# A change to a kernel

A Trainium2 kernel in Tile for eight cores. Each change is traced through the code before it is run; then its result is given, and at the end why.

## The reference

~~~python
import numpy as np
import jax
import jax.numpy as jnp
def _softmax(x, axis=-1):
    return jax.nn.softmax(x, axis=axis)
def _gelu(x):
    return jax.nn.gelu(x, approximate=True)
def _silu(x):
    return jax.nn.silu(x)
def _sigmoid(x):
    return jax.nn.sigmoid(x)
def _layernorm(x, axis=-1, eps=1e-05):
    m = jnp.mean(x, axis=axis, keepdims=True)
    v = jnp.var(x, axis=axis, keepdims=True)
    return (x - m) / jnp.sqrt(v + eps)
def _scatter_add(tgt, idx, src, axis=0):
    return tgt.at[idx].add(src)
def _segment_sum(src, seg, n):
    return jax.ops.segment_sum(src, seg, n)
kernel_name = 'mk_macaron_d1_jaxref_r4_6227c6'
def setup_float32(seed: int=0):
    np.random.seed(seed)
    _w = jnp.asarray
    def _L0_attn_setup():
        import jax, jax.numpy as jnp
        import numpy as np
        LAMBDA_0 = 1.0
        EPS = 1e-06
        key = jax.random.key(0)
        ks = jax.random.split(key, 5)
        B, T, D, H = (4, 512, 256, 128)
        x = jax.random.normal(ks[0], (B, T, D), dtype=jnp.float32)
        Wq = jax.random.normal(ks[1], (H, D), dtype=jnp.float32) * D ** (-0.5)
        Wk = jax.random.normal(ks[2], (H, D), dtype=jnp.float32) * D ** (-0.5)
        Wv = jax.random.normal(ks[3], (H, D), dtype=jnp.float32) * D ** (-0.5)
        Wo = jax.random.normal(ks[4], (D, H), dtype=jnp.float32) * H ** (-0.5)
        bq = jnp.zeros((H,), jnp.float32)
        bk = jnp.zeros((H,), jnp.float32)
        bv = jnp.zeros((H,), jnp.float32)
        bo = jnp.zeros((D,), jnp.float32)
        return {'x': x, 'Wq': Wq, 'bq': bq, 'Wk': Wk, 'bk': bk, 'Wv': Wv, 'bv': bv, 'Wo': Wo, 'bo': bo}
    _L0_attn_in = _L0_attn_setup()
    def _L0_ffn_setup():
        import jax, jax.numpy as jnp
        import numpy as np
        EMB = 256
        FF = 4 * EMB
        def _ternary(w):
            scale = jnp.maximum(jnp.mean(jnp.abs(w)), 1e-08)
            w_t = jnp.clip(jnp.round(w / scale), -1.0, 1.0)
            return w + jax.lax.stop_gradient(w_t - w)
        key = jax.random.key(0)
        kx, k1, k2, kb1, kb2 = jax.random.split(key, 5)
        x = jax.random.normal(kx, (4, 512, EMB), dtype=jnp.float32)
        lim1 = 1.0 / np.sqrt(EMB)
        lim2 = 1.0 / np.sqrt(FF)
        W1 = jax.random.uniform(k1, (FF, EMB), jnp.float32, -lim1, lim1)
        b1 = jax.random.uniform(kb1, (FF,), jnp.float32, -lim1, lim1)
        W2 = jax.random.uniform(k2, (EMB, FF), jnp.float32, -lim2, lim2)
        b2 = jax.random.uniform(kb2, (EMB,), jnp.float32, -lim2, lim2)
        return {'x': x, 'W1': W1, 'b1': b1, 'W2': W2, 'b2': b2}
    _L0_ffn_in = _L0_ffn_setup()
    _d = {'L0_attn_x': _L0_attn_in['x'], 'L0_attn_Wq': _L0_attn_in['Wq'], 'L0_attn_bq': _L0_attn_in['bq'], 'L0_attn_Wk': _L0_attn_in['Wk'], 'L0_attn_bk': _L0_attn_in['bk'], 'L0_attn_Wv': _L0_attn_in['Wv'], 'L0_attn_bv': _L0_attn_in['bv'], 'L0_attn_Wo': _L0_attn_in['Wo'], 'L0_attn_bo': _L0_attn_in['bo'], 'L0_ffn_W1': _L0_ffn_in['W1'], 'L0_ffn_b1': _L0_ffn_in['b1'], 'L0_ffn_W2': _L0_ffn_in['W2'], 'L0_ffn_b2': _L0_ffn_in['b2']}
    _x0 = _d['L0_attn_x']
    _d['L0_attn_x'] = jax.random.normal(jax.random.fold_in(jax.random.key(0), 1), (8, 1024, 256), dtype=_x0.dtype)
    del _x0
    return _d
def reference_float32(L0_attn_x, L0_attn_Wq, L0_attn_bq, L0_attn_Wk, L0_attn_bk, L0_attn_Wv, L0_attn_bv, L0_attn_Wo, L0_attn_bo, L0_ffn_W1, L0_ffn_b1, L0_ffn_W2, L0_ffn_b2):
    def _L0_attn_ref(x, Wq, bq, Wk, bk, Wv, bv, Wo, bo):
        import jax, jax.numpy as jnp
        import numpy as np
        LAMBDA_0 = 1.0
        EPS = 1e-06
        B, T, D = x.shape
        H = Wq.shape[0]
        Q = jnp.einsum('btd,hd->bth', x, Wq) + bq
        K = jnp.einsum('btd,hd->bth', x, Wk) + bk
        V = jnp.einsum('btd,hd->bth', x, Wv) + bv
        A0 = jnp.broadcast_to(jnp.eye(H, dtype=jnp.float32) / LAMBDA_0, (B, H, H))
        M0 = jnp.zeros((B, H, H), jnp.float32)
        def step(carry, qkv):
            A, M = carry
            q, k, v = qkv
            s_t = jnp.sum(k * q, axis=-1, keepdims=True)
            u = k / (jnp.linalg.norm(k, axis=-1, keepdims=True) + EPS)
            Au = jnp.einsum('bij,bj->bi', A, u)
            denom = 1.0 + jnp.sum(u * Au, axis=-1, keepdims=True)
            A = A - jnp.einsum('bi,bj->bij', Au, Au) / denom[..., None]
            z = Au / denom
            alpha = s_t * z
            M = M + jnp.einsum('bi,bj->bij', v, alpha)
            o = jnp.einsum('bij,bj->bi', M, q)
            return ((A, M), o)
        qkv = (jnp.swapaxes(Q, 0, 1), jnp.swapaxes(K, 0, 1), jnp.swapaxes(V, 0, 1))
        _, O = jax.lax.scan(step, (A0, M0), qkv)
        O = jnp.swapaxes(O, 0, 1)
        return jnp.einsum('bth,dh->btd', O, Wo) + bo
    def _L0_ffn_ref(x, W1, b1, W2, b2):
        import jax, jax.numpy as jnp
        import numpy as np
        EMB = 256
        FF = 4 * EMB
        def _ternary(w):
            scale = jnp.maximum(jnp.mean(jnp.abs(w)), 1e-08)
            w_t = jnp.clip(jnp.round(w / scale), -1.0, 1.0)
            return w + jax.lax.stop_gradient(w_t - w)
        h = jnp.einsum('bsd,fd->bsf', x, _ternary(W1)) + b1
        h = jax.nn.gelu(h, approximate=False)
        out = jnp.einsum('bsf,df->bsd', h, _ternary(W2)) + b2
        return out
    x = L0_attn_x
    x = x + 0.5 * _L0_ffn_ref(_layernorm(x, axis=-1), L0_ffn_W1, L0_ffn_b1, L0_ffn_W2, L0_ffn_b2)
    x = x + _L0_attn_ref(_layernorm(x, axis=-1), L0_attn_Wq, L0_attn_bq, L0_attn_Wk, L0_attn_bk, L0_attn_Wv, L0_attn_bv, L0_attn_Wo, L0_attn_bo)
    x = x + 0.5 * _L0_ffn_ref(_layernorm(x, axis=-1), L0_ffn_W1, L0_ffn_b1, L0_ffn_W2, L0_ffn_b2)
    return x
_drawn_inputs = setup_float32
def setup_float32(seed=0):
    import zlib
    import numpy as np
    out = dict(_drawn_inputs(seed))
    spreads = {'L0_attn_bq': (0.0, 0.1),
     'L0_attn_bk': (0.0, 0.1),
     'L0_attn_bv': (0.0, 0.1),
     'L0_attn_bo': (0.0, 2.0)}
    factors = {'L0_ffn_b1': 8.0, 'L0_ffn_b2': 200.0}
    for name, (base, spread) in spreads.items():
        noise = np.random.default_rng([zlib.crc32(name.encode()), seed]).standard_normal(out[name].shape)
        drawn = base * np.exp(spread * noise) if base else spread * noise
        out[name] = jnp.asarray(drawn.astype(out[name].dtype))
    for name, factor in factors.items():
        out[name] = (out[name] * factor).astype(out[name].dtype)
    return out
def setup_inputs():
    return {k: jnp.asarray(v).astype(jnp.bfloat16) for k, v in setup_float32(0).items()}
def reference(**inputs):
    out = reference_float32(**{k: v.astype(jnp.float32) for k, v in inputs.items()})
    return jax.tree.map(lambda v: v.astype(jnp.bfloat16), out)
~~~

## The kernel

This version passes the check below.

~~~python
from contextlib import nullcontext
import numpy as np
import concourse.bass as bass
import concourse.tile as tile
from concourse import mybir
from concourse.libnrt import PhysicalAddress, get_dma_mask_from_physical, logical_to_physical_core_id
F32, BF16, F16, U16 = mybir.dt.float32, mybir.dt.bfloat16, mybir.dt.float16, mybir.dt.uint16
ALU = mybir.AluOpType
ACTF = mybir.ActivationFunctionType
AX = mybir.AxisListType
P = 128
T = 1024
D = 256
H = 128
FF = 1024
NCH = T // P
LEVELS = (64, 32)
LEAF = 32
REP = 4
ITS_R1 = 7
ITS_LV = 5
N_LEAF = 18
PREFIX_KAPPA = {0: 1 + 3 * P, 1: 1 + 7 * P}
def input_shard_spec():
    return {"L0_attn_x": (("core_a", "core_b", "hbm"), None, None)}
def newton_coeffs(kappa, its):
    l = 1.0 / kappa
    out = []
    for k in range(its):
        c = float(np.float16(1 + l))
        hi = c * c / 4
        lo = min(l * (c - l), c - 1)
        s = 1.0 / hi
        l = lo / hi
        if k == its - 1:
            s *= 2.0 / (1 + l)
        out.append((s, c))
    return out
def richardson_steps(kappa, n):
    th, de = (kappa + 1) / 2, (kappa - 1) / 2
    roots = [th + de * np.cos((2 * i + 1) * np.pi / (2 * n)) for i in range(n)]
    order = [max(roots)]
    roots.remove(order[0])
    while roots:
        nxt = max(roots, key=lambda r: sum(np.log(abs(r - q)) for q in order))
        order.append(nxt)
        roots.remove(nxt)
    return [float(1.0 / r) for r in order]
def level_scale(b):
    return float(np.float16(1.0 / (1 + b)))
def const_tables():
    p = np.arange(P)[:, None]
    f = np.arange(P)[None, :]
    cols = {}
    parts = []
    def add(name, arr):
        arr = np.asarray(arr, np.float32).reshape(P, -1)
        cols[name] = (sum(a.shape[1] for a in parts), arr.shape[1])
        parts.append(arr)
    add("ident", p == f)
    add("flip", p + f == P - 1)
    for b in LEVELS:
        pb, fb = p // b, f // b
        same = pb == fb
        add(f"early{b}", np.stack([same & (pb % 2 == 0), same & (pb % 2 == 1)], 1) * level_scale(b))
        sib = (pb // 2 == fb // 2) & (pb != fb)
        add(f"sib{b}", np.stack([sib & (pb % 2 == 0), sib & (pb % 2 == 1)], 1))
    add("leafdiag", (p // LEAF) == (f // LEAF))
    g = np.arange(LEAF)[None, :]
    add("leafeye", (p % LEAF) == g)
    add("leafmask", np.stack([(p % LEAF) < g, (p % LEAF) > g], 1))
    add("causal", np.stack([p <= f, (P - 1 - p) <= f], 1))
    return np.concatenate(parts, 1), cols
def kernel(tc, ins, outs):
    nc = tc.nc
    PE, V, A, G, SY = nc.tensor, nc.vector, nc.scalar, nc.gpsimd, nc.sync
    x_in = ins["L0_attn_x"]
    out = outs[0]
    table_np, cols = const_tables()
    r1c = {g: newton_coeffs(PREFIX_KAPPA[g], ITS_R1) for g in (0, 1)}
    lvc = {b: newton_coeffs(1 + b, ITS_LV) for b in LEVELS}
    newton = {"neg": -1.0}
    for g in (0, 1):
        newton["x1", g] = r1c[g][0][0] * r1c[g][0][1] / PREFIX_KAPPA[g]
        for k in range(1, ITS_R1):
            newton["r1", g, k] = -r1c[g][k][1]
    for b in LEVELS:
        newton["x0", b] = level_scale(b)
        for k in range(ITS_LV):
            newton["lv", b, k] = -lvc[b][k][1]
    table = nc.inline_tensor(table_np.astype(np.float16), name="tables")
    with (
        tc.sbuf_pool(name="const", bufs=1) as cst,
        tc.sbuf_pool(name="res", bufs=1) as res,
        tc.sbuf_pool(name="work", bufs=2) as wk,
        tc.sbuf_pool(name="small", bufs=4) as sm,
        tc.psum_pool(name="ps", bufs=1) as ps,
    ):
        def behind(ins):
            return nullcontext() if ins is None else tc.issue_after(ins)
        def psum(tag, bufs, shape, dt=F32):
            return ps.tile(shape, dt, tag=tag, bufs=bufs, name=tag)
        turn = [0]
        def ps_up(shape=(P, 512), dt=F32):
            turn[0] ^= 1
            return psum(f"up{turn[0]}", 1, list(shape), dt)
        def ps_dn():
            return psum("dn", 1, [P, 2, D])
        def ps_tr(dt, n=1024):
            return psum("tr", 1, [P, n], dt)
        def ps_at(g, shape, dt=F32):
            return psum(f"at{g}", 2, shape, dt)
        with tc.block(schedule_with_timeline_sim=True):
            x_bf = cst.tile([P, NCH, D], BF16, name="x_bf")
            xv = x_in.rearrange("b (n p) d -> p (b n) d", p=P)
            w1 = cst.tile([P, 8, D], BF16, name="w1")
            w2 = cst.tile([P, 2, FF], BF16, name="w2")
            tab = cst.tile([P, table_np.shape[1]], F16, name="tab")
            SY.dma_start(out=x_bf[:, 0:4, :], in_=xv[:, 0:4, :])
            A.dma_start(out=w1[:], in_=ins["L0_ffn_W1"].rearrange("(j p) d -> p j d", p=P))
            brow = cst.tile([9, P], BF16, name="brow")
            SY.dma_start(out=brow[0:8, :], in_=ins["L0_ffn_b1"].rearrange("(j p) -> j p", p=P))
            SY.dma_start(out=brow[8:9, :], in_=ins["L0_attn_bq"][None, :])
            SY.dma_start(out=w2[:], in_=ins["L0_ffn_W2"].rearrange("(k p) f -> p k f", p=P))
            SY.dma_start(out=x_bf[:, 4:8, :], in_=xv[:, 4:8, :])
            b2o = cst.tile([1, 2 * D], BF16, name="b2o")
            SY.dma_start(out=b2o[:, 0:D], in_=ins["L0_ffn_b2"][None, :])
            SY.dma_start(out=b2o[:, D:2 * D], in_=ins["L0_attn_bo"][None, :])
            SY.dma_start(out=tab[:], in_=table[:])
            wqkv = cst.tile([P, 3, D], BF16, name="wqkv")
            for i, n in enumerate(("Wq", "Wk", "Wv")):
                SY.dma_start(out=wqkv[:, i, :], in_=ins["L0_attn_" + n][:, :])
            wo = cst.tile([P, 2, H], BF16, name="wo")
            SY.dma_start(out=wo[:], in_=ins["L0_attn_Wo"].rearrange("(k p) h -> p k h", p=P))
            bqkv = cst.tile([1, 3 * H], BF16, name="bqkv")
            for i, n in enumerate(("bq", "bk", "bv")):
                SY.dma_start(out=bqkv[:, i * H:(i + 1) * H], in_=ins["L0_attn_" + n][None, :])
            def tb(name):
                o, n = cols[name]
                return tab[:, o:o + n]
            id16 = tb("ident")
            idb = cst.tile([P, P], BF16, name="idb")
            G.memset(idb[:], 1.0)
            G.affine_select(idb[:], idb[:], [[-1, P]], ALU.is_equal, 0.0, base=0, channel_multiplier=1)
            flipb = cst.tile([P, P], BF16, name="flipb")
            G.memset(flipb[:], 1.0)
            G.affine_select(flipb[:], flipb[:], [[1, P]], ALU.is_equal, 0.0, base=-(P - 1), channel_multiplier=1)
            ones_row = cst.tile([1, P], BF16, name="ones_row")
            V.memset(ones_row[:], 1.0)
            ones_sq = cst.tile([P, P], F32, name="ones_sq")
            V.memset(ones_sq[:], 1.0)
            ones_bf = cst.tile([P, P], BF16, name="ones_bf")
            V.memset(ones_bf[:], 1.0)
            expn = cst.tile([P, 4], F32, name="expn")
            V.memset(expn[:], -0.5)
            exph = cst.tile([P, 4], F32, name="exph")
            V.memset(exph[:], 0.5)
            warm = cst.tile([P, 1], F32, name="warm")
            A.activation(warm[:], ones_sq[:, 0:1], ACTF.Gelu)
            keys = list(newton)
            ident_all = cst.tile([P, len(keys), P], F16, name="ident_all")
            scaled_np = np.eye(P)[:, None, :] * np.array([newton[k] for k in keys])[None, :, None]
            SY.dma_start(out=ident_all[:], in_=nc.inline_tensor(scaled_np.astype(np.float16), name="scaled_ident")[:])
            ident_c = {k: ident_all[:, i, :] for i, k in enumerate(keys)}
            def threshold(part, n, nm):
                tot = ps_up()
                PE.matmul(tot[:, 0:2], lhsT=ones_sq[:], rhs=part[:], start=True, stop=True)
                th = sm.tile([P, 2], F32, name=f"th_{nm}")
                V.tensor_reduce(th[:, 1:2], tot[:, 0:2], axis=AX.X, op=ALU.add)
                V.tensor_scalar(th[:, 0:1], th[:, 1:2], 1.0 / n, 1e-8, ALU.mult, ALU.max)
                return th[:, 0:1]
            def ternary(dst, src, th):
                neg = wk.tile([P, dst.shape[1], dst.shape[2]], BF16, name="neg")
                V.tensor_scalar(neg[:], src, -2.0, th, ALU.mult, ALU.is_gt)
                V.tensor_scalar(dst, src, 2.0, th, ALU.mult, ALU.is_gt)
                return V.tensor_tensor(dst, dst, neg[:], ALU.subtract).ins
            def ln_stats(src):
                stats = []
                pool_last = None
                for q in range(2):
                    mv = sm.tile([P, 2, 2], F32, name="mv")
                    for i in range(2):
                        st = sm.tile([P, 6], F32, name="bnst")
                        V.bn_stats(st[:], src[:, 2 * q + i, :])
                        last = V.bn_aggr(mv[:, i, :], st[:])
                    rstd = sm.tile([P, 2], F32, name="rstd")
                    with behind(pool_last):
                        G.tensor_scalar(rstd[:], mv[:, :, 1], 1e-5, 1.0, ALU.add, ALU.mult)
                        pool_last = G.tensor_tensor(rstd[:], rstd[:], expn[:, 0:2], ALU.pow).ins
                    stats.append((mv, rstd))
                return stats, last.ins, pool_last
            def ln_apply(src, stats, dst):
                for q, (mv, rstd) in enumerate(stats):
                    nmr = sm.tile([P, 1], F32, name="nmr")
                    V.scalar_tensor_tensor(nmr[:], mv[:, 1, 0:1], -1.0, rstd[:, 1:2], ALU.mult, ALU.mult)
                    last = V.tensor_scalar(dst[:, 2 * q, :], src[:, 2 * q, :], mv[:, 0, 0:1], rstd[:, 0:1], ALU.subtract, ALU.mult)
                    A.activation(dst[:, 2 * q + 1, :], src[:, 2 * q + 1, :], ACTF.Identity, bias=nmr[:], scale=rstd[:, 1:2])
                return last.ins
            def layernorm(src, dst):
                stats, _, last = ln_stats(src)
                ln_apply(src, stats, dst)
                return last
            def transpose_tokens(src, banks, flip_odd=False):
                dst = wk.tile([P, 2, 512], BF16, name="xnT")
                for k in range(2):
                    pt = banks[k]([P, 512], BF16)
                    for i in range(4):
                        PE.transpose(pt[:, i * P:(i + 1) * P], src[:, i, k * P:(k + 1) * P], flipb[:] if flip_odd and i % 2 else idb[:])
                    (V.tensor_copy if k else A.copy)(dst[:, k, :], pt[:])
                return dst
            bank_tr = lambda sh, dt: psum("tr", 1, sh, dt)
            bank_dn = lambda sh, dt: psum("dn", 1, sh, dt)
            bank_up = ps_up
            bank_up1 = lambda sh, dt: psum("up1", 1, sh, dt)
            bank_up0 = lambda sh, dt: psum("up0", 1, sh, dt)
            bank_at = [lambda sh, dt, g=g: ps_at(g, sh, dt) for g in (0, 1)]
            x1 = res.tile([P, NCH, D], F32, name="x1")
            x2 = x1
            xn0 = wk.tile([P, 4, D], BF16, name="xn")
            st0, last_v, last_g = ln_stats(x_bf[:, 0:4, :])
            w1t = cst.tile([P, 2, FF], BF16, name="w1t")
            pw1 = []
            for q in range(2):
                pt = ps_at(0, [P, 1024], BF16)
                for jj in range(4):
                    j = 4 * q + jj
                    for k in range(2):
                        last_t = PE.transpose(pt[:, k * 512 + jj * P:k * 512 + (jj + 1) * P], w1[:, j, k * P:(k + 1) * P], idb[:]).ins
                pw1.append(pt[:].rearrange("p (k f) -> p k f", k=2))
            part1 = sm.tile([P, 2], F32, name="part_w1")
            scr = wk.tile([P, 8, 512], BF16, name="hT")
            A.activation(scr[:, 0:2, :].rearrange("p a b -> p (a b)"), w1[:, 0:4, :].rearrange("p a b -> p (a b)"), ACTF.Abs, accum_out=part1[:, 0:1])
            with behind(last_v):
                last_v = V.tensor_reduce(part1[:, 1:2], w1[:, 4:8, :], axis=AX.XY, op=ALU.add, apply_absolute_value=True).ins
            with behind(last_v):
                last_v = ln_apply(x_bf[:, 0:4, :], st0, xn0)
            with behind(last_v), behind(last_t):
                th1 = threshold(part1, FF * D, "w1")
                last_v = ternary(w1t[:, :, 0:256], pw1[0][:, :, 0:256], th1)
            xnT0 = transpose_tokens(xn0, (bank_tr, bank_dn))
            absw = wk.tile([P, 8, 512], BF16, name="hT")
            absf = absw[:].rearrange("p a b -> p (a b)")
            w2f = w2[:].rearrange("p a b -> p (a b)")
            for q in range(1, 4):
                if q == 2:
                    with behind(last_v):
                        for h in (slice(0, 1024), slice(1024, 2048)):
                            last_v = V.tensor_scalar(absf[:, h].bitcast(U16), w2f[:, h].bitcast(U16), 0x7FFF, None, ALU.bitwise_and).ins
                with behind(last_v):
                    last_v = ternary(w1t[:, :, q * 256:(q + 1) * 256], pw1[q // 2][:, :, q % 2 * 256:(q % 2 + 1) * 256], th1)
            pt = ps_tr(BF16)
            PE.transpose(pt[:, 0:9], brow[:], idb[0:9, 0:9])
            bcol = cst.tile([P, 9], F32, name="bcol")
            V.tensor_copy(bcol[:], pt[:, 0:9])
            w2t = cst.tile([P, 8, D], BF16, name="w2t")
            def transpose_w2():
                for q in range(2):
                    pt = ps_at(1, [P, 1024], BF16)
                    for jj in range(4):
                        for k in range(2):
                            j = q * 4 + jj
                            PE.transpose(pt[:, (jj * 2 + k) * P:(jj * 2 + k + 1) * P], w2[:, k, j * P:(j + 1) * P], idb[:])
                    A.copy(w2t[:, q * 4:q * 4 + 4, :].rearrange("p a b -> p (a b)"), pt[:])
            def ternary_w2():
                tot = psum("dn", 1, [P, 512])
                for q in range(4):
                    PE.matmul(tot[:], lhsT=ones_bf[:], rhs=absf[:, q * 512:(q + 1) * 512], start=(q == 0), stop=(q == 3))
                th = sm.tile([P, 2], F32, name="th_w2")
                A.activation(absw[:, 0, :], tot[:], ACTF.Copy, accum_out=th[:, 1:2])
                V.tensor_scalar(th[:, 0:1], th[:, 1:2], 1.0 / (FF * D), 1e-8, ALU.mult, ALU.max)
                for q in range(2):
                    w = w2t[:, q * 4:q * 4 + 4, :]
                    ternary(w, w, th[:, 0:1])
            wqkvt = cst.tile([P, 2, 3 * H], BF16, name="wqkvt")
            wot = cst.tile([P, D], BF16, name="wot")
            def late_setup():
                pt = ps_tr(BF16)
                for k in range(2):
                    for i in range(3):
                        PE.transpose(pt[:, (k * 3 + i) * P:(k * 3 + i + 1) * P], wqkv[:, i, k * P:(k + 1) * P], idb[:])
                for k in range(2):
                    PE.transpose(pt[:, (6 + k) * P:(7 + k) * P], wo[:, k, :], idb[:])
                V.tensor_copy(wqkvt[:].rearrange("p a b -> p (a b)"), pt[:, 0:768])
                A.copy(wot[:], pt[:, 768:1024])
            def ffn_in(src, hf, banks):
                xn = wk.tile([P, 4, D], BF16, name="xn")
                last = layernorm(src[:, 4 * hf:4 * hf + 4, :], xn)
                return transpose_tokens(xn, banks), last
            def ffn_up(xnT, hT, js=range(8), banks=None):
                for j in js:
                    pu = banks[j % len(banks)]([P, 512], F32) if banks else ps_up()
                    for k in range(2):
                        mm = PE.matmul(pu[:], lhsT=w1t[:, k, j * P:(j + 1) * P], rhs=xnT[:, k, :], start=(k == 0), stop=(k == 1))
                    A.activation(hT[:, j, :], pu[:], ACTF.Gelu, bias=bcol[:, j:j + 1])
                return mm.ins
            def ffn_down(hT, piece, bank, src, dst):
                t, n = piece
                pd = bank([P, n, D], F32)
                for ii in range(n):
                    i = (t + ii) % 4
                    PE.matmul(pd[:, ii, :], lhsT=ones_row[:], rhs=b2o[:, 0:D], start=True, stop=False)
                    for j in range(8):
                        PE.matmul(pd[:, ii, :], lhsT=hT[:, j, i * P:(i + 1) * P], rhs=w2t[:, j, :], start=False, stop=(j == 7))
                V.scalar_tensor_tensor(dst, pd[:], 0.5, src[:, t:t + n, :], ALU.mult, ALU.add)
            uT = res.tile([P, NCH, P], F16, name="uT")
            u = res.tile([P, NCH, H], F16, name="u")
            vs = res.tile([P, NCH, H], BF16, name="vs")
            qT = res.tile([P, NCH, P], BF16, name="qT")
            wz = res.tile([P, NCH, H], F16, name="wz")
            def project(pr):
                bank = bank_at[1 if pr else 0]
                cs = (2 * pr, 2 * pr + 1)
                sl = slice(2 * pr, 2 * pr + 2)
                mv = sm.tile([P, 2, 2], F32, name="mv")
                for i in range(2):
                    st = sm.tile([P, 6], F32, name="bnst")
                    V.bn_stats(st[:], x1[:, cs[i], :])
                    V.bn_aggr(mv[:, i, :], st[:])
                rstd = sm.tile([P, 2], F32, name="rstd")
                G.tensor_scalar(rstd[:], mv[:, :, 1], 1e-5, 1.0, ALU.add, ALU.mult)
                G.tensor_tensor(rstd[:], rstd[:], expn[:, 0:2], ALU.pow)
                xb = wk.tile([P, 2, D], BF16, name="xb")
                for i in range(2):
                    V.tensor_scalar(xb[:, i, :], x1[:, cs[i], :], mv[:, i, 0:1], rstd[:, i:i + 1], ALU.subtract, ALU.mult)
                pt = bank_tr([P, 2, 2 * P], BF16)
                for i in range(2):
                    for k in range(2):
                        PE.transpose(pt[:, k, i * P:(i + 1) * P], xb[:, i, k * P:(k + 1) * P], flipb[:] if i else idb[:])
                xT = wk.tile([P, 2, 2 * P], BF16, name="xT")
                A.copy(xT[:], pt[:])
                ss = sm.tile([P, 2], F32, name="ss")
                sv = sm.tile([P, 2], F32, name="sv")
                qkv = wk.tile([P, 2, 3 * H], F32, name="qkv")
                junk = wk.tile([P, H], F32, name="junk")
                for i in range(2):
                    pk = (bank_up if pr == 3 else bank)([P, 3 * H], F32)
                    PE.matmul(pk[:], lhsT=ones_row[:], rhs=bqkv[:], start=True, stop=False)
                    for k in range(2):
                        PE.matmul(pk[:], lhsT=xT[:, k, i * P:(i + 1) * P], rhs=wqkvt[:, k, :], start=False, stop=(k == 1))
                    if pr < 2:
                        V.tensor_copy(qkv[:, i, :], pk[:])
                        V.scalar_tensor_tensor(junk[:], qkv[:, i, H:2 * H], 1.0, qkv[:, i, H:2 * H], ALU.mult, ALU.mult, accum_out=ss[:, i:i + 1])
                    else:
                        A.activation(junk[:], pk[:, H:2 * H], ACTF.Square, accum_out=ss[:, i:i + 1])
                        A.copy(qkv[:, i, :], pk[:])
                rn = sm.tile([P, 2], F32, name="rn")
                G.tensor_tensor(rn[:], ss[:], exph[:, 0:2], ALU.pow)
                V.tensor_scalar(rn[:], rn[:], 1e-6, None, ALU.add)
                V.reciprocal(rn[:], rn[:])
                A.activation(u[:, cs[0], :], qkv[:, 0, H:2 * H], ACTF.Copy, scale=rn[:, 0:1])
                V.tensor_scalar(u[:, cs[1], :], qkv[:, 1, H:2 * H], rn[:, 1:2], None, ALU.mult)
                pt = bank([P, 2, P], F16)
                for i in range(2):
                    PE.transpose(pt[:, i, :], u[:, cs[i], :], id16)
                V.tensor_copy(uT[:, sl, :], pt[:])
                qb = wk.tile([P, 2, H], BF16, name="qb")
                A.copy(qb[:], qkv[:, :, 0:H])
                pt = bank([P, 2, P], BF16)
                for i in range(2):
                    PE.transpose(pt[:, i, :], qb[:, i, :], flipb[:] if i else idb[:])
                A.copy(qT[:, sl, :], pt[:])
                for i, c in enumerate(cs):
                    V.scalar_tensor_tensor(junk[:], qkv[:, i, 0:H], 1.0, qkv[:, i, H:2 * H], ALU.mult, ALU.mult, accum_out=sv[:, i:i + 1])
                    G.tensor_scalar(vs[:, c, :], qkv[:, i, 2 * H:3 * H], sv[:, i:i + 1], 0.0, ALU.mult, ALU.add)
            def heat(g, dst, src):
                if g == 0:
                    PE.matmul(dst, lhsT=id16, rhs=src, start=True, stop=True, skip_group_check=True)
            def solve(g):
                cs = range(4 * g, 4 * g + 4)
                sl = slice(4 * g, 4 * g + 4)
                mats = [c for c in cs if c > 0]
                m0 = len(mats)
                def idc(key, n):
                    return ident_c[key].unsqueeze(1).to_broadcast([P, n, P])
                al = 1.0 / PREFIX_KAPPA[g]
                groups = [list(range(m0))[0:2], list(range(m0))[2:4]]
                S16, X = [], []
                for q, grp in enumerate(groups):
                    n = len(grp)
                    pS = ps_at(g, [P, n, P])
                    for i, m in enumerate(grp):
                        c = mats[m]
                        for j in range(c):
                            PE.matmul(pS[:, i, :], lhsT=u[:, j, :], rhs=u[:, j, :], start=(j == 0), stop=False)
                        PE.matmul(pS[:, i, :], lhsT=id16, rhs=id16, start=False, stop=True)
                    S_ = wk.tile([P, n, P], F16, name=f"S16_{g}{q}", bufs=1)
                    X_ = wk.tile([P, n, P], F16, name=f"X_{g}{q}")
                    (A.copy if q else V.tensor_copy)(S_[:], pS[:])
                    V.scalar_tensor_tensor(X_[:], S_[:], -r1c[g][0][0] * al * al, idc(("x1", g), n), ALU.mult, ALU.add)
                    S16.append(S_)
                    X.append(X_)
                for k in range(1, ITS_R1):
                    s, c_ = r1c[g][k]
                    Ts = []
                    for q, grp in enumerate(groups):
                        n = len(grp)
                        pT = ps_at(g, [P, 4, P])
                        for i in range(n):
                            PE.matmul(pT[:, i, :], lhsT=S16[q][:, i, :], rhs=X[q][:, i, :], start=True, stop=True)
                        T_ = wk.tile([P, n, P], F16, name=f"T_{g}{q}")
                        (A.copy if q else V.tensor_copy)(T_[:], pT[:, 0:n, :])
                        Ts.append(T_)
                    heat(g, pT[:, 2:2 + n, :], X[-1][:])
                    for q, grp in enumerate(groups):
                        n = len(grp)
                        pX = ps_at(g, [P, 4, P])
                        PE.matmul(pX[:, 0:n, :].rearrange("p a b -> p (a b)"), lhsT=ident_c[("r1", g, k)], rhs=X[q][:].rearrange("p a b -> p (a b)"), start=True, stop=False, skip_group_check=True)
                        for i in range(n):
                            PE.matmul(pX[:, i, :], lhsT=Ts[q][:, i, :], rhs=X[q][:, i, :], start=False, stop=True, skip_group_check=True)
                        X_ = wk.tile([P, n, P], F16, name=f"X_{g}{q}")
                        if q:
                            A.mul(X_[:], pX[:, 0:n, :], -s)
                        else:
                            V.tensor_scalar(X_[:], pX[:, 0:n, :], -s, None, ALU.mult)
                        X[q] = X_
                    heat(g, pX[:, 2:2 + n, :], Ts[-1][:])
                off = 4 - m0
                Y = wk.tile([P, 4, P], F16, name=f"Y_{g}")
                yT = wk.tile([P, 4, P], F16, name=f"yT_{g}")
                pY = ps_at(g, [P, 4, P])
                pYT = ps_at(g, [P, 4, P])
                for i, c in enumerate(cs):
                    if c == 0:
                        PE.matmul(pYT[:, i, :], lhsT=id16, rhs=uT[:, c, :], start=True, stop=True)
                        PE.matmul(pY[:, i, :], lhsT=id16, rhs=u[:, c, :], start=True, stop=True)
                    else:
                        PE.matmul(pYT[:, i, :], lhsT=X[(i - off) // 2][:, (i - off) % 2, :], rhs=uT[:, c, :], start=True, stop=True)
                        PE.matmul(pY[:, i, :], lhsT=uT[:, c, :], rhs=X[(i - off) // 2][:, (i - off) % 2, :], start=True, stop=True)
                V.tensor_copy(yT[:], pYT[:])
                A.copy(Y[:], pY[:])
                pK = ps_at(g, [P, 4, P])
                for i, c in enumerate(cs):
                    PE.matmul(pK[:, i, :], lhsT=yT[:, i, :], rhs=uT[:, c, :], start=True, stop=True)
                K = wk.tile([P, 4, P], F16, name=f"K_{g}")
                V.tensor_tensor(K[:], pK[:], id16.unsqueeze(1).to_broadcast([P, 4, P]), ALU.add)
                pair = lambda t: t[:].rearrange("p (a b) f -> p a (b f)", b=2)
                for b in LEVELS:
                    early = tb(f"early{b}").unsqueeze(1).to_broadcast([P, 2, 2 * P])
                    sib = tb(f"sib{b}").unsqueeze(1).to_broadcast([P, 2, 2 * P])
                    Km = wk.tile([P, 4, P], F16, name=f"Km_{g}")
                    V.tensor_tensor(pair(Km), pair(K), early, ALU.mult)
                    T_ = wk.tile([P, 2, P], F16, name=f"LT_{g}")
                    V.tensor_tensor(T_[:], pair(Km)[:, :, 0:P], pair(Km)[:, :, P:2 * P], ALU.add)
                    C = wk.tile([P, 4, P], F16, name=f"C_{g}")
                    V.tensor_tensor(pair(C), pair(K), sib, ALU.mult)
                    X_ = ident_c["x0", b].unsqueeze(1).to_broadcast([P, 2, P])
                    for k in range(ITS_LV):
                        s, c_ = lvc[b][k]
                        minus_c = ident_c["lv", b, k]
                        if k < ITS_LV - 1:
                            pT = ps_at(g, [P, 2, P])
                            PE.matmul(pT[:], lhsT=minus_c, rhs=T_[:], start=True, stop=False, skip_group_check=True)
                            for i in range(2):
                                PE.matmul(pT[:, i, :], lhsT=T_[:, i, :], rhs=T_[:, i, :], start=False, stop=True, skip_group_check=True)
                        pX = psum(f"up{g}", 1, [P, 2, P])
                        PE.matmul(pX[:], lhsT=minus_c, rhs=X_[:] if k else X_, start=True, stop=False, skip_group_check=True)
                        for i in range(2):
                            PE.matmul(pX[:, i, :], lhsT=T_[:, i, :], rhs=X_[:, i, :], start=False, stop=True, skip_group_check=True)
                        if k < ITS_LV - 1:
                            T_ = wk.tile([P, 2, P], F16, name=f"LT_{g}")
                            V.tensor_scalar(T_[:], pT[:], -s, None, ALU.mult)
                        X_ = wk.tile([P, 2, P], F16, name=f"LX_{g}")
                        A.mul(X_[:], pX[:], -s)
                    Xi = X_
                    pE = ps_at(g, [P, 4, P])
                    for i in range(2):
                        PE.matmul(pair(pE)[:, i, :], lhsT=Xi[:, i, :], rhs=pair(C)[:, i, :], start=True, stop=True)
                    E = wk.tile([P, 4, P], F16, name=f"E_{g}")
                    A.copy(E[:], pE[:])
                    pK = ps_at(g, [P, 4, P])
                    PE.matmul(pK[:], lhsT=ident_c["neg"], rhs=K[:], start=True, stop=False, skip_group_check=True)
                    for i in range(4):
                        PE.matmul(pK[:, i, :], lhsT=C[:, i, :], rhs=E[:, i, :], start=False, stop=True, skip_group_check=True)
                    K2 = wk.tile([P, 4, P], F16, name=f"K_{g}")
                    A.mul(K2[:], pK[:], -1.0)
                    K = K2
                    pY = psum("tr" if g else "dn", 1, [P, 4, P])
                    PE.matmul(pY[:], lhsT=ident_c["neg"], rhs=Y[:], start=True, stop=False, skip_group_check=True)
                    for i in range(4):
                        PE.matmul(pY[:, i, :], lhsT=E[:, i, :], rhs=Y[:, i, :], start=False, stop=True, skip_group_check=True)
                    Y2 = wk.tile([P, 4, P], F16, name=f"Y_{g}")
                    A.mul(Y2[:], pY[:], -1.0)
                    Y = Y2
                Kd = wk.tile([P, 4, P], F16, name=f"Kd_{g}", bufs=1)
                V.tensor_tensor(Kd[:], K[:], tb("leafdiag").unsqueeze(1).to_broadcast([P, 4, P]), ALU.mult)
                pL = ps_at(g, [P, 4, LEAF])
                eye = tb("leafeye")
                for i in range(4):
                    PE.matmul(pL[:, i, :], lhsT=Kd[:, i, :], rhs=eye, start=(i == 0), stop=False, skip_group_check=True)
                lmask = tb("leafmask").unsqueeze(1).to_broadcast([P, 2, 2 * LEAF])
                pr = lambda t: t[:].rearrange("p (a b) f -> p a (b f)", b=2)
                nrep = REP if g else 1
                pZw = psum(f"up{g}", 1, [P, nrep, 4 * LEAF])
                pZ = pZw[:, 0, :].rearrange("p (a f) -> p a f", a=4)
                wide = lambda t: t[:].rearrange("p a f -> p (a f)").unsqueeze(1).to_broadcast([P, nrep, 4 * LEAF])
                PE.matmul(pZ, lhsT=id16, rhs=eye.unsqueeze(1).to_broadcast([P, 4, LEAF]), start=True, stop=False, skip_group_check=True)
                steps = richardson_steps(1.0 + LEAF, N_LEAF)
                for k, om in enumerate(steps):
                    dl = wk.tile([P, 4, LEAF], F16, name=f"dl_{g}")
                    V.scalar_tensor_tensor(pr(dl), pr(pL), -om, lmask, ALU.mult, ALU.mult)
                    for i in range(4):
                        PE.matmul(pL[:, i, :], lhsT=Kd[:, i, :], rhs=dl[:, i, :], start=False, stop=(k == N_LEAF - 1), skip_group_check=True)
                    PE.matmul(pZw[:], lhsT=id16, rhs=wide(dl), start=False, stop=(k == N_LEAF - 1), skip_group_check=True)
                Zd = wk.tile([P, 4, P], F16, name=f"Zd_{g}", bufs=1)
                nb = P // LEAF
                leafdiag = tb("leafdiag").rearrange("p (j f) -> p j f", j=nb).unsqueeze(1)
                for h in range(2):
                    V.tensor_tensor(Zd[:, 2 * h:2 * h + 2, :].rearrange("p a (j f) -> p a j f", j=nb),
                                    pZ[:, 2 * h:2 * h + 2, :].unsqueeze(2).to_broadcast([P, 2, nb, LEAF]), leafdiag.to_broadcast([P, 2, nb, LEAF]), ALU.mult)
                dd = wk.tile([P, 4, LEAF], F32, name=f"lm_{g}")
                V.tensor_tensor(dd[:], pL[:], eye.unsqueeze(1).to_broadcast([P, 4, LEAF]), ALU.mult)
                rd = sm.tile([P, 4], F32, name=f"rd_{g}", bufs=1)
                V.tensor_reduce(rd[:], dd[:], axis=AX.X, op=ALU.add)
                V.reciprocal(rd[:], rd[:])
                pW = ps_at(g, [P, 4, P])
                pWT = ps_at(g, [P, 4, P])
                for i, c in enumerate(cs):
                    PE.matmul(pWT[:, i, :], lhsT=Y[:, i, :], rhs=Zd[:, i, :], start=True, stop=True)
                for i, c in enumerate(cs):
                    PE.matmul(pW[:, i, :], lhsT=Zd[:, i, :], rhs=Y[:, i, :], start=True, stop=True)
                wT = wk.tile([P, 4, P], F16, name=f"wT_{g}", bufs=1)
                V.tensor_copy(wT[:, 0:2, :], pWT[:, 0:2, :])
                A.copy(wT[:, 2:4, :], pWT[:, 2:4, :])
                for i, c in enumerate(cs):
                    if i % 2:
                        V.tensor_scalar(wz[:, c, :], pW[:, i, :], rd[:, i:i + 1], None, ALU.mult)
                    else:
                        A.activation(wz[:, c, :], pW[:, i, :], ACTF.Copy, scale=rd[:, i:i + 1])
                return wT, rd
            def combine(g, st):
                wT, rd = st
                cs = range(4 * g, 4 * g + 4)
                sl = slice(4 * g, 4 * g + 4)
                mats = [c for c in cs if c > 0]
                m0 = len(mats)
                off = 4 - m0
                pair = lambda t: t[:].rearrange("p (a b) f -> p a (b f)", b=2)
                pM = ps_at(g, [P, m0, P])
                for i, c in enumerate(mats):
                    for j in range(c):
                        PE.matmul(pM[:, i, :], lhsT=wz[:, j, :], rhs=vs[:, j, :], start=(j == 0), stop=(j == c - 1))
                M = wk.tile([P, m0, P], BF16, name=f"M_{g}", bufs=1)
                A.copy(M[:], pM[:])
                pP = ps_at(g, [P, 4, P])
                for i, c in enumerate(cs):
                    PE.matmul(pP[:, i, :], lhsT=wT[:, i, :], rhs=qT[:, c, :], start=True, stop=True)
                Pm = wk.tile([P, 4, P], BF16, name=f"Pm_{g}", bufs=1)
                causal = tb("causal")
                for i in range(4):
                    V.scalar_tensor_tensor(Pm[:, i, :], pP[:, i, :], rd[:, i:i + 1], causal[:, i % 2 * P:(i % 2 + 1) * P], ALU.mult, ALU.mult)
                pO = ps_at(g, [P, 4, P])
                for i, c in enumerate(cs):
                    PE.matmul(pO[:, i, :], lhsT=vs[:, c, :], rhs=Pm[:, i, :], start=True, stop=(c == 0))
                    if c > 0:
                        PE.matmul(pO[:, i, :], lhsT=M[:, i - off, :], rhs=qT[:, c, :], start=False, stop=True)
                oT = wk.tile([P, 4, P], BF16, name=f"oT_{g}", bufs=1)
                V.tensor_copy(oT[:, 0:2, :], pO[:, 0:2, :])
                A.copy(oT[:, 2:4, :], pO[:, 2:4, :])
                for i2 in range(2):
                    pd = ps_at(g, [P, 2, D])
                    for ii in range(2):
                        PE.matmul(pd[:, ii, :], lhsT=ones_row[:], rhs=b2o[:, D:2 * D], start=True, stop=False)
                        PE.matmul(pd[:, ii, :], lhsT=oT[:, 2 * i2 + ii, :], rhs=wot[:], start=False, stop=True)
                    o = slice(4 * g + 2 * i2, 4 * g + 2 * i2 + 2)
                    V.tensor_tensor(x2[:, o, :], pd[:], x1[:, o, :], ALU.add)
            x1v = lambda pr: x1[:, 2 * pr:2 * pr + 2, :]
            transpose_w2()
            hT0 = wk.tile([P, 8, 512], BF16, name="hT")
            last_t = ffn_up(xnT0, hT0, range(0, 3))
            with behind(last_t), behind(last_v):
                ternary_w2()
            ffn_up(xnT0, hT0, range(3, 8))
            late_setup()
            with behind(last_v), behind(last_g):
                xnT1, last = ffn_in(x_bf, 1, (bank_tr, bank_at[0]))
            for pr in range(2):
                ffn_down(hT0, (2 * pr, 2), bank_at[1] if pr % 2 else bank_dn, x_bf, x1v(pr))
                with tc.high_priority():
                    project(pr)
            hT1 = wk.tile([P, 8, 512], BF16, name="hT")
            ffn_up(xnT1, hT1)
            for pr in range(2, 4):
                ffn_down(hT1, (2 * pr, 2), bank_up if pr % 2 else bank_dn, x_bf, x1v(pr))
                with tc.high_priority():
                    project(pr)
            with tc.high_priority():
                st0 = solve(0)
            st1 = solve(1)
            with tc.high_priority():
                combine(1, st1)
            combine(0, st0)
            pieces = [(0, 2), (2, 2), (4, 2), (6, 1), (7, 1)]
            yo = [res.tile([P, n, D], BF16, name=f"yo{i}") for i, (t, n) in enumerate(pieces)]
            every = [res.tile([P, 7, n, D], BF16, name=f"every{i}") for i, (t, n) in enumerate(pieces)]
            def ffn_pair(pr):
                g = pr // 2
                sl = slice(2 * pr, 2 * pr + 2)
                mv = sm.tile([P, 2, 2], F32, name="mv")
                for i in range(2):
                    st = sm.tile([P, 6], F32, name="bnst")
                    V.bn_stats(st[:], x2[:, 2 * pr + i, :])
                    V.bn_aggr(mv[:, i, :], st[:])
                rstd = sm.tile([P, 2], F32, name="rstd")
                G.tensor_scalar(rstd[:], mv[:, :, 1], 1e-5, 1.0, ALU.add, ALU.mult)
                G.tensor_tensor(rstd[:], rstd[:], expn[:, 0:2], ALU.pow)
                xn = wk.tile([P, 2, D], BF16, name="xn2", bufs=4)
                for i in range(2):
                    V.tensor_scalar(xn[:, i, :], x2[:, 2 * pr + i, :], mv[:, i, 0:1], rstd[:, i:i + 1], ALU.subtract, ALU.mult)
                pt = (bank_tr if g else bank_dn)([P, 2, 2, P], BF16)
                for k in range(2):
                    for i in range(2):
                        PE.transpose(pt[:, k, i, :], xn[:, i, k * P:(k + 1) * P], idb[:])
                xnT = wk.tile([P, 2, 2 * P], BF16, name="xnT2", bufs=4)
                V.tensor_copy(xnT[:].rearrange("p a b -> p (a b)"), pt[:].rearrange("p a b c -> p (a b c)"))
                hT = wk.tile([P, 8, 2 * P], BF16, name="hT2", bufs=3)
                for j in range(8):
                    pu = (bank_at[g] if j % 2 else ((bank_up0, bank_up1)[g]))([P, 2 * P], F32)
                    for k in range(2):
                        PE.matmul(pu[:], lhsT=w1t[:, k, j * P:(j + 1) * P], rhs=xnT[:, k, :], start=(k == 0), stop=(k == 1))
                    A.activation(hT[:, j, :], pu[:], ACTF.Gelu, bias=bcol[:, j:j + 1])
                for grp in (((0,), (1,)) if pr == 3 else ((0, 1),)):
                    pd = (bank_at[0] if g else bank_dn)([P, 2, D], F32)
                    for ii in grp:
                        PE.matmul(pd[:, ii, :], lhsT=ones_row[:], rhs=b2o[:, 0:D], start=True, stop=False)
                        for j in range(8):
                            PE.matmul(pd[:, ii, :], lhsT=hT[:, j, ii * P:(ii + 1) * P], rhs=w2t[:, j, :], start=False, stop=(j == 7))
                    n = len(grp)
                    dst = yo[pr][:] if pr < 3 else yo[3 + grp[0]][:]
                    V.scalar_tensor_tensor(dst, pd[:, grp[0]:grp[0] + n, :], 0.5, x2[:, 2 * pr + grp[0]:2 * pr + grp[0] + n, :], ALU.mult, ALU.add)
            for pr in range(4):
                ffn_pair(pr)
        ov = out.rearrange("r (n p) d -> p r n d", p=P)
        with tc.collective(replica_groups=[list(range(8))], shared_outs=[e[:] for e in every], sems=len(pieces)) as cc:
            for i, (t, n) in enumerate(pieces):
                for arm in tc.SwitchCoreId([mybir.EngineType.Pool, mybir.EngineType.SP], n=256):
                    rank = arm.logical % 8
                    me = arm.pa.phys
                    if rank:
                        root = logical_to_physical_core_id(arm.logical - rank, arm.node_id_4, trn_type="TRN2")
                        pa = PhysicalAddress.from_phys(root, node_id=arm.node_id_4)
                        cc.remote_dma(every[i][:, rank - 1].rearrange("p n d -> p (n d)"), yo[i][:].rearrange("p n d -> p (n d)"), remote_sem=cc.sems[i], pid=pa.pnc, routing_id=pa.rid, dma_engine_mask=get_dma_mask_from_physical(me, root))
                    else:
                        if i == 0:
                            cc.wait_entry_barrier(synchronizes=[every[0][:]])
                        SY.dma_start(out=ov[:, 0, t:t + n], in_=yo[i][:])
                        inc = 0
                        for r in range(1, 8):
                            src = logical_to_physical_core_id(arm.logical + r, arm.node_id_4, trn_type="TRN2")
                            inc += bin(get_dma_mask_from_physical(src, me)).count("1")
                        cc.wait_inc(cc.sems[i], inc, acquire=[every[i][:]])
                        for m in range(n):
                            SY.dma_start(out=ov[:, 1:8, t + m], in_=every[i][:, :, m])
~~~

## The check

Each version is built for the chip and then run in the instruction-level simulator with its race detector on. The run must end, and the outputs must be finite and agree with the reference within bounds. A version can fail by a data race, a semaphore race, a deadlock, NaN or inf, wrong values, a read of memory that it has not written, or a refusal by the build. The simulator fills memory that was never written with NaN and refuses most reads of bytes that still belong to an earlier tile. Tile gives a tile its slot at its first write; tiles of one tag take their slots in the order in which the code first writes them, while other ready work may be reordered; a deadlock over slots is found when the kernel is built. The race detector takes semaphore waits and drains, with what follows from them, as order. Queue order serves between TensorE's matmuls and transposes, except in the row-tile case below; on another engine it does not order a compute instruction's write after an earlier compute instruction's read, whatever the distance. It also counts as data races, when nothing orders them, two engines on one PSUM bank and 32-partition quadrant, reads included; two matmuls from different row tiles of one tiling mode into one bank and quadrant; and two Pool instructions in which different Q7 cores both read or both write the same 16 partitions, the cores being counted from each operand's start partition. A wait on an engine's compute instruction covers its earlier compute instructions. Most reads of SBUF or PSUM bytes last written under another tensor's name are refused, padding included.

## Change 1, to the kernel above

~~~diff
--- before.py
+++ after.py
@@ -483,12 +483,14 @@
                     Y = Y2
                 Kd = wk.tile([P, 4, P], F16, name=f"Kd_{g}", bufs=1)
                 V.tensor_tensor(Kd[:], K[:], tb("leafdiag").unsqueeze(1).to_broadcast([P, 4, P]), ALU.mult)
-                pL = ps_at(g, [P, 4, LEAF])
+                pLw = ps_at(g, [P, REP, 4 * LEAF])
+                pL = pLw[:, 0, :].rearrange("p (a f) -> p a f", a=4)
                 eye = tb("leafeye")
                 for i in range(4):
                     PE.matmul(pL[:, i, :], lhsT=Kd[:, i, :], rhs=eye, start=(i == 0), stop=False, skip_group_check=True)
                 lmask = tb("leafmask").unsqueeze(1).to_broadcast([P, 2, 2 * LEAF])
                 pr = lambda t: t[:].rearrange("p (a b) f -> p a (b f)", b=2)
+                pLp = pLw[:, 0, :].rearrange("p (a bf) -> p a bf", a=2)
                 nrep = REP if g else 1
                 pZw = psum(f"up{g}", 1, [P, nrep, 4 * LEAF])
                 pZ = pZw[:, 0, :].rearrange("p (a f) -> p a f", a=4)
@@ -497,10 +499,12 @@
                 steps = richardson_steps(1.0 + LEAF, N_LEAF)
                 for k, om in enumerate(steps):
                     dl = wk.tile([P, 4, LEAF], F16, name=f"dl_{g}")
-                    V.scalar_tensor_tensor(pr(dl), pr(pL), -om, lmask, ALU.mult, ALU.mult)
+                    V.scalar_tensor_tensor(pr(dl), pLp, -om, lmask, ALU.mult, ALU.mult)
                     for i in range(4):
                         PE.matmul(pL[:, i, :], lhsT=Kd[:, i, :], rhs=dl[:, i, :], start=False, stop=(k == N_LEAF - 1), skip_group_check=True)
                     PE.matmul(pZw[:], lhsT=id16, rhs=wide(dl), start=False, stop=(k == N_LEAF - 1), skip_group_check=True)
+                    if g:
+                        PE.matmul(pLw[:, 1:3, :], lhsT=id16, rhs=wide(dl)[:, 0:2, :], start=True, stop=True, skip_group_check=True)
                 Zd = wk.tile([P, 4, P], F16, name=f"Zd_{g}", bufs=1)
                 nb = P // LEAF
                 leafdiag = tb("leafdiag").rearrange("p (j f) -> p j f", j=nb).unsqueeze(1)
@@ -508,7 +512,7 @@
                     V.tensor_tensor(Zd[:, 2 * h:2 * h + 2, :].rearrange("p a (j f) -> p a j f", j=nb),
                                     pZ[:, 2 * h:2 * h + 2, :].unsqueeze(2).to_broadcast([P, 2, nb, LEAF]), leafdiag.to_broadcast([P, 2, nb, LEAF]), ALU.mult)
                 dd = wk.tile([P, 4, LEAF], F32, name=f"lm_{g}")
-                V.tensor_tensor(dd[:], pL[:], eye.unsqueeze(1).to_broadcast([P, 4, LEAF]), ALU.mult)
+                V.tensor_tensor(dd[:], pL, eye.unsqueeze(1).to_broadcast([P, 4, LEAF]), ALU.mult)
                 rd = sm.tile([P, 4], F32, name=f"rd_{g}", bufs=1)
                 V.tensor_reduce(rd[:], dd[:], axis=AX.X, op=ALU.add)
                 V.reciprocal(rd[:], rd[:])
~~~

### Trace

1. The hunks, in order.
   - Hunk 1: the tile `pL` of [P, 4, LEAF] under tag `at{g}` becomes `pLw` of [P, REP, 4*LEAF]. `pL` is now a view of repeat 0, and `pLp` is a second view of it.
   - Hunk 2: the mask step reads `pLp` instead of `pr(pL)`. For g = 1, a new matmul writes `pLw[:, 1:3, :]` with `start=True` in each of the 18 trips.
   - Hunk 3: `dd` reads `pL` in place of `pL[:]`.

2. Shapes and space. `pLw` holds 4*128 = 512 fp32 per partition, which is 2048 B or exactly one bank. The tag already carries [P, 4, P] fp32 tiles of the same size, so its slots do not grow. `pLp` is [P, 2, 64], matching `pr(dl)` and `lmask`. `pL` is [P, 4, 32], as before. `wide(dl)[:, 0:2, :]` is [P, 2, 128] because nrep is 4 for g = 1, and the destination `pLw[:, 1:3, :]` is also [P, 2, 128]. An fp16 moving operand with 256 output columns inside one bank is legal.

3. Are unwritten PSUM bytes read? Only repeat 0 is read, through `pLp` and `pL`. Its 128 columns are written by the four `rhs=eye` matmuls, the first with `start=True`. Repeats 1 and 2 are write-only, and repeat 3 is untouched. No unwritten byte is consumed.

4. Does the new matmul race with VectorE's read of `pLp`? Both touch one bank and all four quadrants. They belong to one tile, so Tile orders the two engines on that bank with semaphores. Between the matmuls themselves there is TensorE queue order, with full 128-row operands and hence no different row tiles. The suspicion of a bank conflict closes there.

5. What does `start=True` do to repeat 0? The Trainium skill's page "PSUM — Partial Sum Buffer" states that such a matmul clears the written-bits of the whole 2 KiB bank on the quadrants it writes, not merely of its own columns; data stays. Output covers 128 partitions, so all bits of `pL`'s 128 columns are cleared as well. A later `start=False` matmul then overwrites instead of adding.

6. Running the loop for g = 1:
   - Before k = 0: `pL` = Kd's leaf columns, bits set.
   - k = 0: `dl` = -om * masked `pL`; the four `start=False` matmuls add Kd*dl, which is correct. The new matmul then clears the bank's bits.
   - k = 1: `dl` is formed from correct data, but the four matmuls find clear bits and overwrite: `pL` = Kd*dl alone. They set the bits, and the new matmul clears them again.
   - k = 9: again only Kd times the latest `dl`; the accumulated residual is lost.
   - k = 17: the final `pL` is Kd*dl of that trip. The clear afterwards does not change data.

   `pZw` lies in tag `up1`, another bank, so its accumulation is unaffected.

7. Is the result merely wrong, or not finite? `leafmask` is `(p % LEAF) < g` for even chunks and `> g` for odd ones. For an even chunk, column 0 has no row with p%32 < 0, so its `dl` column is zero in every trip. For an odd chunk the same holds for column 31. In the original, those `pL` columns stay at Kd's column, with diagonal about 1 or more, because only zero is added. Here, from k = 1 on, the overwrite stores Kd*0 = 0 there.

8. Following that zero: `dd` multiplies `pL` by `leafeye`, which keeps column p%32 on partition p. On partitions 0, 32, 64 and 96 of an even chunk the kept entry is 0, and the other 31 products are zero because of the eye. `V.tensor_reduce` gives `rd` = 0, and `V.reciprocal(rd[:], rd[:])` gives infinity. Odd chunks have it on partitions 31, 63, 95 and 127.

9. The infinity spreads: `wz` is `pW` scaled by `rd`, and `Pm` is `pP` * `rd` * `causal`. Causal zeros times infinity give NaN. `Pm` enters `pO`, then `x2` and the output.

10. Could scheduling avoid it? The added matmul writes the same bank of the same tile as the `pL` matmuls, so on TensorE's queue it keeps its place among them. Most clears must precede the last `pL` matmuls. A single clear before a later write suffices to zero those columns.

11. Hunk 3 only drops a redundant index. For g = 0 no new matmul is issued, so that half is numerically unchanged.

12. Weighing: no build, race or slot fault appears. The bit clear is certain, and it corrupts the residual generally; the exact zero pivot makes a non-finite reciprocal before any output comparison. The forecast is inf, then NaN, arising in `rd` of `solve(1)`.

Verdict before the run: it produces NaN or inf (chance of passing: 3 in 100).

### Result

The version produced NaN or inf.

~~~text
concourse.bass_interp.WorkerFailure: Worker process crashed during simulation: 1 (exit code 1), 2 (exit code 1), 3 (exit code 1), 4 (exit code 1), 5 (exit code 1), 6 (exit code 1), 7 (exit code 1), 8 (exit code 1)
Worker 1 raised bass_rust.NonfiniteError: rd_1_1719 has 128 nonfinite elements, 100%
(The other workers' errors are in this exception's `raised`, and on stderr.)
~~~

## Trying a fix

Steps 5 and 6 found it. `rd_1_1719` is `rd` of `solve(1)`; 128 elements likely means one of its four columns. Step 8's zero pivots give only four per column, so step 6's lost residual likely let `dl` shrink to fp16 zero everywhere. The repair must stop the repeated clears.

~~~diff
--- before.py
+++ after.py
@@ -505,5 +505,5 @@
                     PE.matmul(pZw[:], lhsT=id16, rhs=wide(dl), start=False, stop=(k == N_LEAF - 1), skip_group_check=True)
                     if g:
-                        PE.matmul(pLw[:, 1:3, :], lhsT=id16, rhs=wide(dl)[:, 0:2, :], start=True, stop=True, skip_group_check=True)
+                        PE.matmul(pLw[:, 1:3, :], lhsT=id16, rhs=wide(dl)[:, 0:2, :], start=False, stop=(k == N_LEAF - 1), skip_group_check=True)
                 Zd = wk.tile([P, 4, P], F16, name=f"Zd_{g}", bufs=1)
                 nb = P // LEAF
~~~

Only the first `rhs=eye` matmul now clears the bank, so `pL` keeps its residual over 18 trips. Repeats 1 and 2 start with clear bits: trip 0 overwrites them, later trips add finite `dl` values, and nothing reads them. `pZw` already widens its writes this way. Space and slots stay the same. The remaining risk is a complaint hidden behind the first fault, such as an ordering one, but one tile and one bank make that unlikely. Chance of passing: 95 in 100.

The patched version passed the check.

The pass confirms that the flag was the fault: the one changed line cures it, with the widened tile and the added matmul kept. It gives up nothing of the change, since repeats 1 and 2 are never read. The patched version was not run on a chip. That `dl` shrinks to fp16 zero everywhere was not measured. The 18 accumulating writes could also go to a tile in another bank, at the price of a slot.

## Why change 1 failed

The rule that decides the case is from the Trainium skill's PSUM page: a matmul with `start=True` clears the written-bits of its whole 2 KiB bank on every quadrant it writes, and leaves the data outside its own output. Before the change, the only `start=True` matmul into the bank of `pL` was the first `rhs=eye` one, ahead of the loop, so the loop's matmuls into `pL` all found set bits and added to the residual. The page measured this clearing on trn2 silicon, so a chip would lose the same residual without raising an error; the harm is not confined to the checker.

The trace in hindsight. The forecast was right, and by the true cause. Steps 5 and 6 decided it. Steps 7 and 8 are narrower than the result: the exact zeros they derive cover 4 partitions in each of 4 chunks, 16 of the 512 values in `rd`, while the message says 100% of the 128 values it counts. The rest likely comes from the shrinking `dl`, which the trace did not follow. The failing run settles the doubt of step 7, whether the damage is non-finite, and shows the stop at `rd`, before the spread described in step 9.

To carry over. When a matmul is added to spare columns of a PSUM bank that holds an open accumulation, check its `start` flag: `start=True` clears the written-bits of the neighbouring columns too, so their next accumulating matmul overwrites.
